# A change to a kernel

A Trainium2 kernel in Tile for eight cores. Each change is traced through the code before it is run; then its result is given, and at the end why.

## The reference

~~~python
import numpy as np
import jax
import jax.numpy as jnp
def _softmax(x, axis=-1):
    return jax.nn.softmax(x, axis=axis)
def _gelu(x):
    return jax.nn.gelu(x, approximate=True)
def _silu(x):
    return jax.nn.silu(x)
def _sigmoid(x):
    return jax.nn.sigmoid(x)
def _layernorm(x, axis=-1, eps=1e-5):
    m = jnp.mean(x, axis=axis, keepdims=True)
    v = jnp.var(x, axis=axis, keepdims=True)
    return (x - m) / jnp.sqrt(v + eps)
def _scatter_add(tgt, idx, src, axis=0):
    return tgt.at[idx].add(src)
def _segment_sum(src, seg, n):
    return jax.ops.segment_sum(src, seg, n)
kernel_name = 'mk_conv_preact_d1_conv_nchw128_13a5b9'
def setup_float32(seed: int = 0):
    np.random.seed(seed)
    _w = jnp.asarray
    def _rec_inputs():
        import jax
        import jax.numpy as jnp
        _gk = jax.random.key(0)
        x = -0.0003929 + 0.9999 * jax.random.normal(jax.random.fold_in(_gk, 1), (2, 128, 256, 256), jnp.float32)
        return x
    x = _rec_inputs()
    def _L0_conv_setup():
        import jax, jax.numpy as jnp
        import numpy as np
        H, N, LMAX, KCH = (128, 64, 256, 2)
        def _ssm_kernel(A_re, A_im, C_re, C_im, log_dt, L):
            A = A_re + 1j * A_im
            C = C_re + 1j * C_im
            dt = jnp.exp(log_dt)
            dtA = dt[:, None] * A
            K = C * (jnp.exp(dtA) - 1.0) / A
            vand = jnp.exp(dtA[:, :, None] * jnp.arange(L, dtype=dtA.real.dtype))
            return 2.0 * jnp.einsum('chn,hnl->chl', K, vand).real
        def _bidir_pad(k, L_in):
            k0, k1 = (k[:1], k[1:])
            fwd = jnp.pad(k0, ((0, 0), (0, 0), (0, L_in)))
            bwd = jnp.pad(k1[..., ::-1], ((0, 0), (0, 0), (L_in, 0)))
            return fwd + bwd
        key = jax.random.key(0)
        ks = jax.random.split(key, 8)
        B, L1, L2 = (2, 256, 256)
        u = jax.random.normal(ks[0], (B, H, L1, L2), jnp.float32)
        D = jax.random.normal(ks[1], (1, H), jnp.float32)
        def kparams(k_c, k_ci, k_dt):
            A_re = -0.5 * jnp.ones((H, N), jnp.float32)
            A_im = jnp.pi * jnp.broadcast_to(jnp.arange(N, dtype=jnp.float32), (H, N))
            C_re = jax.random.normal(k_c, (KCH, H, N), jnp.float32) * 0.5 ** 0.5
            C_im = jax.random.normal(k_ci, (KCH, H, N), jnp.float32) * 0.5 ** 0.5
            log_dt = jax.random.uniform(k_dt, (H,), jnp.float32, minval=np.log(0.001), maxval=np.log(0.1))
            return (A_re, A_im, C_re, C_im, log_dt)
        A_re0, A_im0, C_re0, C_im0, log_dt0 = kparams(ks[2], ks[3], ks[4])
        A_re1, A_im1, C_re1, C_im1, log_dt1 = kparams(ks[5], ks[6], ks[7])
        return {'u': u, 'D': D, 'A_re0': A_re0, 'A_im0': A_im0, 'C_re0': C_re0, 'C_im0': C_im0, 'log_dt0': log_dt0, 'A_re1': A_re1, 'A_im1': A_im1, 'C_re1': C_re1, 'C_im1': C_im1, 'log_dt1': log_dt1}
    _L0_conv_all = _L0_conv_setup()
    _L0_conv_in = {k: v for k, v in _L0_conv_all.items() if k in ('D', 'A_re0', 'A_im0', 'C_re0', 'C_im0', 'log_dt0', 'A_re1', 'A_im1', 'C_re1', 'C_im1', 'log_dt1', )}
    del _L0_conv_all
    return {
        "x": x,
        "L0_conv_D": _L0_conv_in["D"],
        "L0_conv_A_re0": _L0_conv_in["A_re0"],
        "L0_conv_A_im0": _L0_conv_in["A_im0"],
        "L0_conv_C_re0": _L0_conv_in["C_re0"],
        "L0_conv_C_im0": _L0_conv_in["C_im0"],
        "L0_conv_log_dt0": _L0_conv_in["log_dt0"],
        "L0_conv_A_re1": _L0_conv_in["A_re1"],
        "L0_conv_A_im1": _L0_conv_in["A_im1"],
        "L0_conv_C_re1": _L0_conv_in["C_re1"],
        "L0_conv_C_im1": _L0_conv_in["C_im1"],
        "L0_conv_log_dt1": _L0_conv_in["log_dt1"],
    }
def reference_float32(x, L0_conv_D, L0_conv_A_re0, L0_conv_A_im0, L0_conv_C_re0, L0_conv_C_im0, L0_conv_log_dt0, L0_conv_A_re1, L0_conv_A_im1, L0_conv_C_re1, L0_conv_C_im1, L0_conv_log_dt1):
    import jax
    import jax.numpy as jnp
    def _L0_conv_ref(u, D, A_re0, A_im0, C_re0, C_im0, log_dt0, A_re1, A_im1, C_re1, C_im1, log_dt1):
        import jax, jax.numpy as jnp
        import numpy as np
        H, N, LMAX, KCH = (128, 64, 256, 2)
        def _ssm_kernel(A_re, A_im, C_re, C_im, log_dt, L):
            A = A_re + 1j * A_im
            C = C_re + 1j * C_im
            dt = jnp.exp(log_dt)
            dtA = dt[:, None] * A
            K = C * (jnp.exp(dtA) - 1.0) / A
            vand = jnp.exp(dtA[:, :, None] * jnp.arange(L, dtype=dtA.real.dtype))
            return 2.0 * jnp.einsum('chn,hnl->chl', K, vand).real
        def _bidir_pad(k, L_in):
            k0, k1 = (k[:1], k[1:])
            fwd = jnp.pad(k0, ((0, 0), (0, 0), (0, L_in)))
            bwd = jnp.pad(k1[..., ::-1], ((0, 0), (0, 0), (L_in, 0)))
            return fwd + bwd
        B, _, L1, L2 = u.shape
        Lk1, Lk2 = (min(L1, LMAX), min(L2, LMAX))
        k1 = _bidir_pad(_ssm_kernel(A_re0, A_im0, C_re0, C_im0, log_dt0, Lk1), L1)
        k2 = _bidir_pad(_ssm_kernel(A_re1, A_im1, C_re1, C_im1, log_dt1, Lk2), L2)
        P1, P2 = (L1 + Lk1, L2 + Lk2)
        u_f = jnp.fft.rfftn(u, s=(P1, P2), axes=(-2, -1))
        kf1 = jnp.fft.fft(k1, n=P1, axis=-1)
        kf2 = jnp.fft.rfft(k2, n=P2, axis=-1)
        k_f = jnp.einsum('chm,chn->chmn', kf1, kf2)
        y_f = jnp.einsum('bhmn,chmn->bchmn', u_f, k_f)
        y = jnp.fft.irfftn(y_f, s=(P1, P2), axes=(-2, -1))[..., :L1, :L2]
        y = y + jnp.einsum('bhxy,ch->bchxy', u, D)
        return y.reshape(B, -1, L1, L2)
    def _gn(v, G=32, eps=1e-5):
        B_, C_, H_, W_ = v.shape
        g = v.reshape(B_, G, C_ // G, H_, W_)
        m = jnp.mean(g, axis=(2, 3, 4), keepdims=True)
        s = jnp.var(g, axis=(2, 3, 4), keepdims=True)
        return ((g - m) / jnp.sqrt(s + eps)).reshape(v.shape)
    def _ln_c(v, eps=1e-6):
        m = jnp.mean(v, axis=1, keepdims=True)
        s = jnp.var(v, axis=1, keepdims=True)
        return (v - m) / jnp.sqrt(s + eps)
    def _ln_t(v, eps=1e-5):
        m = jnp.mean(v, axis=-1, keepdims=True)
        s = jnp.var(v, axis=-1, keepdims=True)
        return (v - m) / jnp.sqrt(s + eps)
    def _to_tokens(v):
        B_, C_, H_, W_ = v.shape
        return v.reshape(B_, C_, H_ * W_).transpose(0, 2, 1)
    def _from_tokens(t, like):
        B_, C_, H_, W_ = like.shape
        return t.transpose(0, 2, 1).reshape(B_, C_, H_, W_)
    x = x + _L0_conv_ref(_gn(x), L0_conv_D, L0_conv_A_re0, L0_conv_A_im0, L0_conv_C_re0, L0_conv_C_im0, L0_conv_log_dt0, L0_conv_A_re1, L0_conv_A_im1, L0_conv_C_re1, L0_conv_C_im1, L0_conv_log_dt1)
    return x
_drawn_inputs = setup_float32
def setup_float32(seed=0):
    import zlib
    import numpy as np
    out = dict(_drawn_inputs(seed))
    spreads = {'L0_conv_A_re0': (-0.5, 0.2), 'L0_conv_A_re1': (-0.5, 0.2)}
    factors = {}
    for name, (base, spread) in spreads.items():
        noise = np.random.default_rng([zlib.crc32(name.encode()), seed]).standard_normal(out[name].shape)
        drawn = base * np.exp(spread * noise) if base else spread * noise
        out[name] = jnp.asarray(drawn.astype(out[name].dtype))
    for name, factor in factors.items():
        out[name] = (out[name] * factor).astype(out[name].dtype)
    return out
def setup_inputs():
    return {k: jnp.asarray(v).astype(jnp.bfloat16) for k, v in setup_float32(0).items()}
def reference(**inputs):
    out = reference_float32(**{k: v.astype(jnp.float32) for k, v in inputs.items()})
    return jax.tree.map(lambda v: v.astype(jnp.bfloat16), out)
~~~

## The kernel

This version passes the check below.

~~~python
import math
import concourse.bass as bass
from concourse import mybir
from concourse.kernels.custom_comms.operand import get_peer_info
from concourse.libnrt import PhysicalAddress, logical_to_physical_core_id
BF = mybir.dt.bfloat16
F32 = mybir.dt.float32
I32 = mybir.dt.int32
A = mybir.AluOpType
ACTF = mybir.ActivationFunctionType
MAGIC = float(1.5 * 2**23)
PI2 = 2.0 * math.pi
S = 3
NCH = 8
FIRST = (1, 1, 2)
def input_shard_spec():
    ch = ("core_a", "core_b", "hbm")
    spec = {"x": (None, ch, None, None), "L0_conv_D": (None, ch)}
    for k in "01":
        spec["L0_conv_A_re" + k] = (ch, None)
        spec["L0_conv_A_im" + k] = (ch, None)
        spec["L0_conv_C_re" + k] = (None, ch, None)
        spec["L0_conv_C_im" + k] = (None, ch, None)
        spec["L0_conv_log_dt" + k] = (ch,)
    return spec
def pieces(k):
    sizes = FIRST if k == 0 else (4,)
    lo = 0
    for n in sizes:
        yield lo, lo + n
        lo += n
def rev(ap, start, count):
    return bass.AP(ap.tensor, ap.offset + start * ap.ap[1][0], [list(ap.ap[0]), [-ap.ap[1][0], count]])
def bc(ap, dims):
    return bass.AP(ap.tensor, ap.offset, [list(ap.ap[0])] + [list(d) for d in dims])
def kernel(tc, ins, outs):
    nc = tc.nc
    out = outs[0]
    ins = {n: h[tuple(slice(None) for _ in h.shape)] for n, h in ins.items()}
    x = ins["x"]
    ov = out.rearrange("b c (p q) w -> p b c (q w)", p=128)
    xv = x.rearrange("b c (p q) w -> p b c (q w)", p=128)
    with (
        tc.sbuf_pool(name="const", bufs=1) as cp,
        tc.sbuf_pool(name="prep", bufs=1) as pp,
        tc.sbuf_pool(name="work", bufs=3) as wp,
        tc.tile_pool(name="scr", bufs=1, space=bass.MemoryType.DRAM) as dp,
        tc.psum_pool(name="psp", bufs=1) as psp,
        tc.psum_pool(name="pst", bufs=2) as pst,
        tc.psum_pool(name="psw", bufs=1) as psw,
        tc.psum_pool(name="psz", bufs=2) as psz,
        tc.psum_pool(name="psy", bufs=2) as psy,
    ):
        X = [cp.tile([128, 4, 512], BF, name=f"X{k}") for k in range(NCH)]
        O = [cp.tile([128, 4, 512], BF, name=f"O{k}") for k in range(NCH)]
        R = cp.tile([128, 7, S, 4, 512], BF, name="R")
        V_, S_, P_, G_ = nc.vector, nc.scalar, nc.tensor, nc.gpsimd
        nf = len(FIRST)
        shared = tc.collective(replica_groups=[list(range(8))], shared_outs=[R[:]], sems=7 * (S + nf - 1) + S)
        cc = shared.__enter__()
        order = tc.manual_schedule(
            engines={
                mybir.EngineType.PE,
                mybir.EngineType.DVE,
                mybir.EngineType.Activation,
                mybir.EngineType.SP,
                mybir.EngineType.Pool,
            }
        )
        order.__enter__()
        S_.preload_act_table(ACTF.Exp)
        idle = cp.tile([128, 256], BF, name="idle")
        V_.memset(idle[:], 0.0)
        ident = cp.tile([64, 64], BF, name="ident")
        V_.memset(ident[:], 0.0)
        li = cp.tile([128, 40], I32, name="li")
        spare = psw.tile([128, 256], F32, name="spare")
        def warm(n):
            for _ in range(n):
                P_.matmul(spare[:], idle[:, 0:128], idle[:], start=True, stop=True)
        pA = cp.tile([16, 2, 2, 64], BF, name="pA")
        pC = cp.tile([32, 2, 2, 64], BF, name="pC")
        ldt = cp.tile([128, 2, 16], BF, name="ldt")
        Db = cp.tile([128, 16], BF, name="Db")
        def load_x(k):
            g, b = k // 2, k % 2
            nc.sync.dma_start(out=X[k][:], in_=xv[:, b, 4 * g : 4 * g + 4])
        for k in range(2):
            nc.sync.dma_start(out=pA[:, 1, k], in_=ins[f"L0_conv_A_im{k}"])
            S_.dma_start(out=pA[:, 0, k], in_=ins[f"L0_conv_A_re{k}"])
            G_.dma_start(out=ldt[:, k], in_=ins[f"L0_conv_log_dt{k}"].partition_broadcast(128))
        for k in range(2):
            nc.sync.dma_start(out=pC[:, 1, k], in_=ins[f"L0_conv_C_im{k}"].rearrange("d h n -> (d h) n"))
            S_.dma_start(out=pC[:, 0, k], in_=ins[f"L0_conv_C_re{k}"].rearrange("d h n -> (d h) n"))
        G_.affine_select(
            out=ident[:], in_=ident[:], compare_op=A.not_equal, fill=1.0, base=0, pattern=[[-1, 64]], channel_multiplier=1
        )
        G_.iota(li[:, 0:8], pattern=[[32, 8]], base=0, channel_multiplier=0)
        G_.iota(li[:, 8:40], pattern=[[1, 32]], base=0, channel_multiplier=0)
        G_.dma_start(out=Db[:], in_=ins["L0_conv_D"].rearrange("o h -> (o h)").partition_broadcast(128))
        for k in range(5):
            load_x(k)
        warm(14)
        power = cp.tile([128, 1], F32, name="power")
        V_.memset(power[:], -0.5)
        L = cp.tile([128, 40], F32, name="L")
        phi = cp.tile([128, 5], F32, name="phi")
        for half, vals in enumerate(((0.25, 0.5, 0.25, 0.25, 0.0), (0.5, -0.25, 0.0, 0.25, 0.0))):
            for j, v in enumerate(vals):
                V_.memset(phi[64 * half : 64 * half + 64, j : j + 1], v)
        ones = cp.tile([128, 128], F32, name="ones")
        V_.memset(ones[:], 1.0 / (128.0 * 2048.0))
        column = cp.tile([128, 1], BF, name="column")
        V_.memset(column[:], 1.0)
        V_.tensor_copy(L[:], li[:])
        PTA = pst.tile([128, 2, 4, 2, 4], F32, name="PTA", tag="tb")
        PTC = pst.tile([128, 4, 4, 2, 4], F32, name="PTC", tag="tb")
        halves = [slice(0, 64), slice(64, 128)]
        for rows in halves:
            for j in range(2):
                for k in range(2):
                    P_.matmul(PTA[rows, j, :, k, :], pA[:, j, k], ident[0:16, 0:16], start=True, stop=True)
        for rows in halves:
            for j in range(2):
                for k in range(2):
                    P_.matmul(PTC[rows, 2 * j : 2 * j + 2, :, k, :], pC[:, j, k], ident[0:32, 0:32], start=True, stop=True)
        warm(7)
        dt = cp.tile([128, 32], F32, name="dt")
        S_.activation(
            dt[:].rearrange("p (g k h) -> p k g h", g=4, k=2), ldt[:].rearrange("p k (g h) -> p k g h", g=4), ACTF.Exp
        )
        PA = cp.tile([128, 2, 32], F32, name="PA")
        PC = cp.tile([128, 4, 32], F32, name="PC")
        ar = cp.tile([128, 32], F32, name="ar")
        at = cp.tile([128, 32], F32, name="at")
        V_.tensor_copy(PA[:], PTA[:].rearrange("p j g k h -> p j (g k h)"))
        V_.tensor_tensor(ar[:], PA[:, 0], dt[:], A.mult)
        XE = [pp.tile([128, 8, 40], F32, name=f"xe{g}") for g in range(4)]
        SB = [pp.tile([128, 144 if g == 0 else 128], F32, name=f"sb{g}") for g in range(4)]
        SV = [pp.tile([128, 8, 32], F32, name=f"sv{g}") for g in range(4)]
        E1 = cp.tile([128, 32], F32, name="E1")
        S_.activation(E1[:], ar[:], ACTF.Exp)
        def amplitudes(g, engine):
            xl = XE[g]
            engine.tensor_tensor(xl[:], bc(ar[:, 8 * g :], [[1, 8], [0, 40]]), bc(L[:], [[0, 8], [1, 40]]), A.mult)
            S_.activation(xl[:], xl[:], ACTF.Exp)
        def phases(g):
            e8 = at[:, 8 * g :]
            n = 144 if g == 0 else 128
            ya = pp.tile([128, 8, 8], F32, name=f"ya{g}", tag="ya", bufs=2)
            ta = pp.tile([128, 144], F32, name=f"ta{g}", tag="ta", bufs=2)
            yb = pp.tile([128, 8, 32], F32, name=f"yb{g}", tag="yb", bufs=2)
            tv = yb[:].rearrange("p e b -> p (e b)")
            ra = pp.tile([128, 144], F32, name=f"ra{g}", tag="ra")
            rv = pp.tile([128, 256], F32, name=f"rv{g}", tag="rv")
            V_.tensor_tensor(ya[:], bc(e8, [[1, 8], [0, 8]]), bc(L[:], [[0, 8], [1, 8]]), A.mult)
            V_.tensor_tensor(yb[:], bc(e8, [[1, 8], [0, 32]]), bc(L[:, 8:40], [[0, 8], [1, 32]]), A.mult)
            V_.tensor_tensor(
                ta[:, 0:128].rearrange("p (v e a) -> p v e a", v=2, e=8),
                bc(ya[:], [[0, 2], [8, 8], [1, 8]]),
                bc(phi[:], [[1, 2], [0, 8], [0, 8]]),
                A.add,
            )
            if g == 0:
                one_step(ta[:, 128:144], 0, 8)
            V_.tensor_scalar(tv, tv, phi[:, 2:3], None, A.add)
            V_.tensor_scalar(ra[:, 0:n], ta[:, 0:n], MAGIC, MAGIC, A.add, A.subtract)
            V_.tensor_scalar(rv[:], tv, MAGIC, MAGIC, A.add, A.subtract)
            V_.tensor_tensor(ra[:, 0:n], ta[:, 0:n], ra[:, 0:n], A.subtract)
            if g == 0:
                V_.reciprocal(inv[:, :, 0:8], inv[:, :, 0:8])
            V_.tensor_tensor(rv[:], tv, rv[:], A.subtract)
            S_.activation(SB[g][:], ra[:, 0:n], ACTF.Sin, scale=PI2)
            S_.activation(SV[g][:].rearrange("p e b -> p (e b)"), rv[:], ACTF.Sin, scale=PI2)
        def one_step(dst, lo, n):
            V_.tensor_tensor(
                dst.rearrange("p (v e) -> p v e", v=2),
                bc(at[:, lo:], [[0, 2], [1, n]]),
                bc(phi[:, 3:5], [[1, 2], [0, n]]),
                A.add,
            )
        V_.scalar_tensor_tensor(at[:], PA[:, 1], 1.0 / PI2, dt[:], A.mult, A.mult)
        amplitudes(0, G_)
        S_.preload_act_table(ACTF.Sin)
        def small(name, n=1):
            return cp.tile([128, n, 32], F32, name=name)
        sq, inv, wv, q1, q2, Gv = small("sq", 2), small("inv"), small("wv", 2), small("q1", 4), small("q2", 4), small("Gv", 4)
        ec, h1, h2 = small("ec", 2), small("h1", 4), small("h2", 4)
        K = small("K", 4)
        G_.tensor_tensor(sq[:], PA[:], PA[:], A.mult)
        G_.tensor_tensor(inv[:, 0], sq[:, 0], sq[:, 1], A.add)
        def ratios(lo, n):
            e = slice(lo, lo + n)
            G_.tensor_tensor(wv[:, :, e], PA[:, :, e], bc(inv[:, 0, lo:], [[0, 2], [1, n]]), A.mult)
            G_.tensor_tensor(q1[:, :, e], PC[:, :, e], bc(wv[:, 0, lo:], [[0, 4], [1, n]]), A.mult)
            G_.tensor_tensor(q2[:, :, e], PC[:, :, e], bc(wv[:, 1, lo:], [[0, 4], [1, n]]), A.mult)
            G_.tensor_tensor(Gv[:, 0:2, e], q1[:, 0:2, e], q2[:, 2:4, e], A.add)
            G_.tensor_tensor(Gv[:, 2:4, e], q1[:, 2:4, e], q2[:, 0:2, e], A.subtract)
        def step_factor(engine, lo, n, turn):
            e = slice(lo, lo + n)
            engine.tensor_tensor(
                ec[:, :, e], turn.rearrange("p (v e) -> p v e", v=2), bc(E1[:, lo:], [[0, 2], [1, n]]), A.mult
            )
            yield
            engine.tensor_scalar(ec[:, 0, e], ec[:, 0, e], 1.0, None, A.subtract)
            engine.tensor_tensor(h2[:, :, e], Gv[:, :, e], bc(ec[:, 1, lo:], [[0, 4], [1, n]]), A.mult)
            engine.tensor_tensor(h1[:, :, e], Gv[:, :, e], bc(ec[:, 0, lo:], [[0, 4], [1, n]]), A.mult)
            yield
            engine.tensor_tensor(K[:, 0:2, e], h1[:, 0:2, e], h2[:, 2:4, e], A.subtract)
            engine.tensor_tensor(K[:, 2:4, e], h1[:, 2:4, e], h2[:, 0:2, e], A.add)
            yield
        phases(0)
        V_.tensor_scalar(PC[:], PTC[:].rearrange("p j g k h -> p j (g k h)"), 2.0, None, A.mult)
        ratios(0, 8)
        XN, ends = {}, {}
        def stats(k):
            g = k // 2
            mv = wp.tile([128, 2], F32, name=f"mv{k}", tag="mv")
            st = wp.tile([128, 4], F32, name=f"st{k}", tag="st")
            sc = wp.tile([128, 2, 4], F32, name=f"sc{k}", tag="sc")
            sp = psp.tile([128, 4], F32, name=f"sp{k}", tag="sp")
            XN[k] = wp.tile([128, 4, 512], BF, name=f"xn{k}", tag="xn", bufs=2)
            def squares():
                S_.activation(O[k][:], X[k][:], ACTF.Square, accum_out=mv[:, 1:2])
            def sums():
                for i in range(16):
                    c, w = divmod(i, 4)
                    P_.matmul(sp[:, 0:1], X[k][:, c, 128 * w : 128 * w + 128], column[:], start=i == 0, stop=i == 15)
                V_.tensor_copy(mv[:, 0:1], sp[:, 0:1])
            def total():
                P_.matmul(sp[:, 2:4], ones[:], mv[:], start=True, stop=True)
                V_.tensor_copy(st[:, 0:2], sp[:, 2:4])
                V_.tensor_tensor(st[:, 2:3], st[:, 0:1], st[:, 0:1], A.mult)
                V_.tensor_tensor(st[:, 3:4], st[:, 1:2], st[:, 2:3], A.subtract)
                V_.tensor_scalar(st[:, 3:4], st[:, 3:4], 0.0, 1e-5, A.max, A.add)
            def root():
                v, y, w = st[:, 3:4], st[:, 1:2], st[:, 2:3]
                if k < 2:
                    G_.tensor_tensor(y, v, power[:], A.pow)
                    return
                yi = y.bitcast(I32)
                V_.tensor_scalar(yi, v.bitcast(I32), 1, None, A.logical_shift_right)
                V_.tensor_scalar(yi, yi, -1, 0x5F3759DF, A.mult, A.add)
                for _ in range(3):
                    V_.scalar_tensor_tensor(w, y, v, y, A.mult, A.mult)
                    V_.tensor_scalar(w, w, -0.5, 1.5, A.mult, A.add)
                    V_.tensor_tensor(y, y, w, A.mult)
            def scales():
                V_.scalar_tensor_tensor(st[:, 2:3], st[:, 0:1], -1.0, st[:, 1:2], A.mult, A.mult)
                d4 = Db[:, 4 * g : 4 * g + 4]
                V_.tensor_scalar(sc[:, 0], d4, st[:, 1:2], 1.0, A.mult, A.add)
                V_.tensor_scalar(sc[:, 1], d4, st[:, 2:3], None, A.mult)
            def normal(c):
                cs = slice(c, c + 1) if k == 0 else slice(0, 4)
                V_.tensor_scalar(XN[k][:, cs], X[k][:, cs], st[:, 1:2], st[:, 2:3], A.mult, A.add)
            def skip(c):
                lo, hi = sc[:, 0, c : c + 1], sc[:, 1, c : c + 1]
                S_.activation(O[k][:, c], X[k][:, c], ACTF.Identity, bias=hi, scale=lo)
            return dict(squares=squares, sums=sums, total=total, root=root, scales=scales, normal=normal, skip=skip)
        first = stats(0)
        first["squares"]()
        first["sums"]()
        def backwards(ap, n):
            return bass.AP(ap.tensor, ap.offset + n - 1, [list(ap.ap[0]), [-1, n]])
        KS = {}
        def taps(g):
            xe, sb, sv = XE[g], SB[g], SV[g]
            own = step_factor(V_, 0, 8, sb[:, 128:144]) if g == 0 else iter(())
            next(own, None)
            V_.tensor_tensor(
                sb[:, 0:128].rearrange("p (v e a) -> p v e a", v=2, e=8),
                sb[:, 0:128].rearrange("p (v e a) -> p v e a", v=2, e=8),
                bc(xe[:], [[0, 2], [40, 8], [1, 8]]),
                A.mult,
            )
            next(own, None)
            V_.tensor_tensor(sv[:], sv[:], xe[:, :, 8:40], A.mult)
            next(own, None)
            M = pp.tile([128, 2, 8, 8], F32, name=f"M{g}", tag="M", bufs=2)
            t = pp.tile([128, 2, 8, 8], F32, name=f"t{g}", tag="t", bufs=2)
            for c in range(2):
                for dst, part in ((M, 0), (t, 1)):
                    first, way = (7, -1) if c == 0 else (0, 1)
                    V_.tensor_tensor(
                        dst[:, c],
                        bc(K[:, 2 * part + c, 8 * g :], [[1, 8], [0, 8]]),
                        bc(sb[:, 64 * part + first :], [[8, 8], [way, 8]]),
                        A.mult,
                    )
            V_.tensor_tensor(M[:], M[:], t[:], A.add)
            KS[g] = pp.tile([8, 8, 2, 32], BF, name=f"ks{g}", tag="ks", bufs=2)
            kp = [pst.tile([8, 4, 2, 32], F32, name=f"kp{g}{v}", tag="tb") for v in range(2)]
            for e in range(8):
                P_.matmul(kp[e // 4][:, e % 4, 0], M[:, 0, e], backwards(sv[:, e], 32), start=True, stop=True)
                P_.matmul(kp[e // 4][:, e % 4, 1], M[:, 1, e], sv[:, e], start=True, stop=True)
            yield
            for v in range(2):
                S_.activation(KS[g][:].rearrange("a (h v) c b -> a v h c b", v=2)[:, v], kp[v][:], ACTF.Copy)
            yield
        T = {}
        def toeplitz(g, queue):
            scr = dp.tile([8, 512], BF, name=f"scr{g}")
            queue.dma_start(out=scr[:].rearrange("e (c a b) -> a e c b", c=2, a=8), in_=KS[g][:])
            parts = ((0, 1), (1, 3)) if g == 0 else ((0, 4),)
            for lo, n in parts:
                t = cp.tile([128, n, 2, 258], BF, name=f"T{g}{lo}")
                for c in range(n):
                    T[4 * g + lo + c] = t[:, c, 0], t[:, c, 1]
                queue.dma_start(
                    out=t[:].rearrange("p h v f -> p (h v) f")[:, :, 0:257],
                    in_=bass.AP(scr[:].tensor, scr[:].offset + 1024 * lo, [[2, 128], [512, 2 * n], [1, 257]]),
                )
        def gather(k):
            def rsem(r, i):
                return cc.sems[(r - 1) * (S + nf - 1) + (k % S if i == 0 else S + i - 1)]
            credit = cc.sems[7 * (S + nf - 1) :]
            b, g, s = k % 2, k // 2, k % S
            for arm in tc.SwitchCoreId([mybir.EngineType.Pool, mybir.EngineType.SP], n=128):
                rank = arm.logical % 8
                base = arm.logical - rank
                def pa(r):
                    phys = logical_to_physical_core_id(base + r, arm.node_id_4, trn_type="TRN2")
                    return PhysicalAddress.from_phys(phys, node_id=arm.pa.node_id)
                if rank == 0:
                    if k == 0:
                        cc.wait_entry_barrier(synchronizes=[R[:]])
                    for i, (lo, hi) in enumerate(pieces(k)):
                        nc.sync.dma_start(out=ov[:, b, 4 * g + lo : 4 * g + hi], in_=O[k][:, lo:hi])
                        for r in range(1, 8):
                            slot = R[:, r - 1, s, lo:hi]
                            n = get_peer_info(pa(r), arm.pa).peer_dma_mask.bit_count()
                            cc.wait_inc(rsem(r, i), n, acquire=[slot])
                            ch = 16 * r + 4 * g
                            nc.sync.dma_start(out=ov[:, b, ch + lo : ch + hi], in_=slot)
                    if 0 <= k - 1 < NCH - S:
                        for r in range(1, 8):
                            to = get_peer_info(arm.pa, pa(r))
                            one = to.peer_dma_mask & -to.peer_dma_mask
                            cc.remote_sem_update(
                                credit[(k - 1) % S],
                                pid=to.peer_pid,
                                routing_id=to.peer_routing_id,
                                dma_engine_mask=one,
                                release=[R[:, r - 1, (k - 1) % S]],
                            )
                else:
                    to = get_peer_info(arm.pa, pa(0))
                    if k >= S:
                        cc.wait_inc(credit[s], 1, block_collective=True)
                    for i, (lo, hi) in enumerate(pieces(k)):
                        cc.remote_dma(
                            R[:, rank - 1, s, lo:hi],
                            O[k][:, lo:hi],
                            remote_sem=rsem(rank, i),
                            pid=to.peer_pid,
                            routing_id=to.peer_routing_id,
                            dma_engine_mask=to.peer_dma_mask,
                        )
        def rows_pass(n):
            k, c = divmod(n, 4)
            t1, xi = T[4 * (k // 2) + c][0], XN[k][:, c]
            z = psz.tile([128, 2, 256], F32, name=f"z{n}", tag="z")
            for cq in range(2):
                for rq in range(2):
                    lhs = bass.AP(xi.tensor, xi.offset + 256 * rq + cq, [list(xi.ap[0]), [2, 128]])
                    P_.matmul(z[:, cq], lhs, rev(t1, 255 + rq, 256), start=rq == 0, stop=rq == 1)
            zs = wp.tile([128, 2, 256], BF, name=f"zs{n}", tag="zs")
            ends[2] = S_.activation(zs[:], z[:], ACTF.Copy)
            return zs
        def columns_pass(n, zs):
            k, c = divmod(n, 4)
            t2 = T[4 * (k // 2) + c][1]
            y = psy.tile([128, 2, 256], F32, name=f"y{n}", tag="y")
            for iq in range(2):
                for cq in range(2):
                    zi = zs[:, cq]
                    lhs = bass.AP(zi.tensor, zi.offset + iq, [list(zi.ap[0]), [2, 128]])
                    ends[1] = P_.matmul(y[:, iq], lhs, rev(t2, 255 + cq, 256), start=cq == 0, stop=cq == 1)
            ends[0] = V_.tensor_tensor(O[k][:, c], y[:].rearrange("p q w -> p (q w)"), O[k][:, c], A.add)
        def convs(k, between=None):
            held = None
            for c in range(4):
                n = 4 * k + c
                zs = rows_pass(n)
                if held:
                    columns_pass(*held)
                held = n, zs
                if between:
                    between(c)
            columns_pass(*held)
        warm(30)
        one = taps(0)
        next(one)
        rest = cp.tile([128, 2, 48], F32, name="rest")
        turn = cp.tile([128, 48], F32, name="turn")
        one_step(rest[:, 0], 8, 24)
        V_.tensor_scalar(rest[:, 1], rest[:, 0], MAGIC, MAGIC, A.add, A.subtract)
        V_.reciprocal(inv[:, :, 8:32], inv[:, :, 8:32])
        V_.tensor_tensor(rest[:, 1], rest[:, 0], rest[:, 1], A.subtract)
        S_.activation(turn[:], rest[:, 1], ACTF.Sin, scale=PI2)
        next(one)
        toeplitz(0, nc.sync)
        for k in range(5, NCH):
            load_x(k)
        S_.preload_act_table(ACTF.Exp)
        for g in range(1, 4):
            amplitudes(g, G_)
        S_.preload_act_table(ACTF.Sin)
        ratios(8, 24)
        for _ in step_factor(G_, 8, 24, turn[:]):
            pass
        phases(1)
        first["total"]()
        first["root"]()
        warm(24)
        first["scales"]()
        for c in range(4):
            first["normal"](c)
        first["skip"](0)
        second = stats(1)
        def between(c):
            if c == 1:
                two = taps(1)
                next(two)
                first["skip"](1)
                next(two)
                toeplitz(1, G_)
            elif c:
                first["skip"](c)
        convs(0, between)
        behind = [ends[j].ins for j in range(3)]
        gather(0)
        second["squares"]()
        second["sums"]()
        second["total"]()
        second["root"]()
        second["scales"]()
        second["normal"](0)
        second["skip"](0)
        convs(1, lambda c: second["skip"](c + 1) if c < 3 else None)
        order.__exit__(None, None, None)
        with tc.issue_after(behind[0]), tc.issue_after(behind[1]), tc.issue_after(behind[2]):
            gather(1)
            for k in range(2, NCH):
                one = stats(k)
                for name in ("squares", "sums", "total", "root", "scales"):
                    one[name]()
                one["normal"](0)
                for c in range(4):
                    one["skip"](c)
                if k < 4:
                    phases(k)
                    for _ in taps(k):
                        pass
                    toeplitz(k, G_)
                convs(k)
                gather(k)
        shared.__exit__(None, None, None)
~~~

## The check

Each version is built for the chip and then run in the instruction-level simulator with its race detector on. The run must end, and the outputs must be finite and agree with the reference within bounds. A version can fail by a data race, a semaphore race, a deadlock, NaN or inf, wrong values, a read of memory that it has not written, or a refusal by the build. The simulator fills memory that was never written with NaN and refuses most reads of bytes that still belong to an earlier tile. Tile gives a tile its slot at its first write; tiles of one tag take their slots in the order in which the code first writes them, while other ready work may be reordered; a deadlock over slots is found when the kernel is built.

## Change 1, to the kernel above

~~~diff
--- before.py
+++ after.py
@@ -82,25 +82,26 @@
         pC = cp.tile([32, 2, 2, 64], BF, name="pC")
         ldt = cp.tile([128, 2, 16], BF, name="ldt")
         Db = cp.tile([128, 16], BF, name="Db")
-        def load_x(k):
+        def load_x(k, queue=nc.sync):
             g, b = k // 2, k % 2
-            nc.sync.dma_start(out=X[k][:], in_=xv[:, b, 4 * g : 4 * g + 4])
+            queue.dma_start(out=X[k][:], in_=xv[:, b, 4 * g : 4 * g + 4])
         for k in range(2):
             nc.sync.dma_start(out=pA[:, 1, k], in_=ins[f"L0_conv_A_im{k}"])
             S_.dma_start(out=pA[:, 0, k], in_=ins[f"L0_conv_A_re{k}"])
-            G_.dma_start(out=ldt[:, k], in_=ins[f"L0_conv_log_dt{k}"].partition_broadcast(128))
-        for k in range(2):
-            nc.sync.dma_start(out=pC[:, 1, k], in_=ins[f"L0_conv_C_im{k}"].rearrange("d h n -> (d h) n"))
-            S_.dma_start(out=pC[:, 0, k], in_=ins[f"L0_conv_C_re{k}"].rearrange("d h n -> (d h) n"))
+        for k, queue in enumerate((nc.sync, G_)):
+            queue.dma_start(out=ldt[:, k], in_=ins[f"L0_conv_log_dt{k}"].partition_broadcast(128))
+        for j, k, queue in ((0, 0, S_), (1, 0, nc.sync), (0, 1, S_), (1, 1, G_)):
+            queue.dma_start(
+                out=pC[:, j, k], in_=ins[f"L0_conv_C_{'im' if j else 're'}{k}"].rearrange("d h n -> (d h) n")
+            )
         G_.affine_select(
             out=ident[:], in_=ident[:], compare_op=A.not_equal, fill=1.0, base=0, pattern=[[-1, 64]], channel_multiplier=1
         )
         G_.iota(li[:, 0:8], pattern=[[32, 8]], base=0, channel_multiplier=0)
         G_.iota(li[:, 8:40], pattern=[[1, 32]], base=0, channel_multiplier=0)
         G_.dma_start(out=Db[:], in_=ins["L0_conv_D"].rearrange("o h -> (o h)").partition_broadcast(128))
-        for k in range(5):
+        for k in range(4):
             load_x(k)
-        warm(14)
         power = cp.tile([128, 1], F32, name="power")
         V_.memset(power[:], -0.5)
         L = cp.tile([128, 40], F32, name="L")
@@ -163,6 +164,7 @@
             )
             if g == 0:
                 one_step(ta[:, 128:144], 0, 8)
+                V_.tensor_scalar(PC[:], PTC[:].rearrange("p j g k h -> p j (g k h)"), 2.0, None, A.mult)
             V_.tensor_scalar(tv, tv, phi[:, 2:3], None, A.add)
             V_.tensor_scalar(ra[:, 0:n], ta[:, 0:n], MAGIC, MAGIC, A.add, A.subtract)
             V_.tensor_scalar(rv[:], tv, MAGIC, MAGIC, A.add, A.subtract)
@@ -210,7 +212,6 @@
             engine.tensor_tensor(K[:, 2:4, e], h1[:, 2:4, e], h2[:, 0:2, e], A.add)
             yield
         phases(0)
-        V_.tensor_scalar(PC[:], PTC[:].rearrange("p j g k h -> p j (g k h)"), 2.0, None, A.mult)
         ratios(0, 8)
         XN, ends = {}, {}
         def stats(k):
@@ -255,6 +256,9 @@
                 V_.tensor_scalar(XN[k][:, cs], X[k][:, cs], st[:, 1:2], st[:, 2:3], A.mult, A.add)
             def skip(c):
                 lo, hi = sc[:, 0, c : c + 1], sc[:, 1, c : c + 1]
+                if k == 0 and c == 0:
+                    V_.tensor_scalar(O[k][:, c], X[k][:, c], lo, hi, A.mult, A.add)
+                    return
                 S_.activation(O[k][:, c], X[k][:, c], ACTF.Identity, bias=hi, scale=lo)
             return dict(squares=squares, sums=sums, total=total, root=root, scales=scales, normal=normal, skip=skip)
         first = stats(0)
@@ -288,6 +292,7 @@
                         A.mult,
                     )
             V_.tensor_tensor(M[:], M[:], t[:], A.add)
+            yield
             KS[g] = pp.tile([8, 8, 2, 32], BF, name=f"ks{g}", tag="ks", bufs=2)
             kp = [pst.tile([8, 4, 2, 32], F32, name=f"kp{g}{v}", tag="tb") for v in range(2)]
             for e in range(8):
@@ -301,6 +306,7 @@
         def toeplitz(g, queue):
             scr = dp.tile([8, 512], BF, name=f"scr{g}")
             queue.dma_start(out=scr[:].rearrange("e (c a b) -> a e c b", c=2, a=8), in_=KS[g][:])
+            yield
             parts = ((0, 1), (1, 3)) if g == 0 else ((0, 4),)
             for lo, n in parts:
                 t = cp.tile([128, n, 2, 258], BF, name=f"T{g}{lo}")
@@ -310,11 +316,12 @@
                     out=t[:].rearrange("p h v f -> p (h v) f")[:, :, 0:257],
                     in_=bass.AP(scr[:].tensor, scr[:].offset + 1024 * lo, [[2, 128], [512, 2 * n], [1, 257]]),
                 )
-        def gather(k):
+        def gather(k, which=range(nf)):
             def rsem(r, i):
                 return cc.sems[(r - 1) * (S + nf - 1) + (k % S if i == 0 else S + i - 1)]
             credit = cc.sems[7 * (S + nf - 1) :]
             b, g, s = k % 2, k // 2, k % S
+            travel = [(i, lo, hi) for i, (lo, hi) in enumerate(pieces(k)) if i in which]
             for arm in tc.SwitchCoreId([mybir.EngineType.Pool, mybir.EngineType.SP], n=128):
                 rank = arm.logical % 8
                 base = arm.logical - rank
@@ -322,9 +329,9 @@
                     phys = logical_to_physical_core_id(base + r, arm.node_id_4, trn_type="TRN2")
                     return PhysicalAddress.from_phys(phys, node_id=arm.pa.node_id)
                 if rank == 0:
-                    if k == 0:
+                    if k == 0 and 0 in which:
                         cc.wait_entry_barrier(synchronizes=[R[:]])
-                    for i, (lo, hi) in enumerate(pieces(k)):
+                    for i, lo, hi in travel:
                         nc.sync.dma_start(out=ov[:, b, 4 * g + lo : 4 * g + hi], in_=O[k][:, lo:hi])
                         for r in range(1, 8):
                             slot = R[:, r - 1, s, lo:hi]
@@ -347,7 +354,7 @@
                     to = get_peer_info(arm.pa, pa(0))
                     if k >= S:
                         cc.wait_inc(credit[s], 1, block_collective=True)
-                    for i, (lo, hi) in enumerate(pieces(k)):
+                    for i, lo, hi in travel:
                         cc.remote_dma(
                             R[:, rank - 1, s, lo:hi],
                             O[k][:, lo:hi],
@@ -385,10 +392,13 @@
                 if held:
                     columns_pass(*held)
                 held = n, zs
+                if n == 0:
+                    columns_pass(*held)
+                    held = None
                 if between:
                     between(c)
             columns_pass(*held)
-        warm(30)
+        warm(10)
         one = taps(0)
         next(one)
         rest = cp.tile([128, 2, 48], F32, name="rest")
@@ -399,39 +409,51 @@
         V_.tensor_tensor(rest[:, 1], rest[:, 0], rest[:, 1], A.subtract)
         S_.activation(turn[:], rest[:, 1], ACTF.Sin, scale=PI2)
         next(one)
-        toeplitz(0, nc.sync)
-        for k in range(5, NCH):
-            load_x(k)
+        next(one)
+        load = toeplitz(0, nc.sync)
+        next(load)
+        load_x(4)
+        next(load, None)
+        load_x(5)
+        load_x(6)
         S_.preload_act_table(ACTF.Exp)
         for g in range(1, 4):
             amplitudes(g, G_)
         S_.preload_act_table(ACTF.Sin)
         ratios(8, 24)
+        first["total"]()
+        first["root"]()
         for _ in step_factor(G_, 8, 24, turn[:]):
             pass
         phases(1)
-        first["total"]()
-        first["root"]()
-        warm(24)
+        warm(10)
+        second = stats(1)
+        second["sums"]()
+        warm(10)
         first["scales"]()
-        for c in range(4):
+        first["normal"](0)
+        first["skip"](0)
+        for c in range(1, 4):
             first["normal"](c)
-        first["skip"](0)
-        second = stats(1)
+        two = taps(1)
+        next(two)
+        late = toeplitz(1, G_)
         def between(c):
-            if c == 1:
-                two = taps(1)
+            if c == 0:
                 next(two)
-                first["skip"](1)
                 next(two)
-                toeplitz(1, G_)
-            elif c:
-                first["skip"](c)
+                gather(0, (0,))
+                load_x(7, G_)
+                next(late)
+                next(late, None)
+            if c == 2:
+                gather(0, (1,))
+            if c < 3:
+                first["skip"](c + 1)
         convs(0, between)
         behind = [ends[j].ins for j in range(3)]
-        gather(0)
+        gather(0, (2,))
         second["squares"]()
-        second["sums"]()
         second["total"]()
         second["root"]()
         second["scales"]()
@@ -452,7 +474,8 @@
                     phases(k)
                     for _ in taps(k):
                         pass
-                    toeplitz(k, G_)
+                    for _ in toeplitz(k, G_):
+                        pass
                 convs(k)
                 gather(k)
         shared.__exit__(None, None, None)
~~~

### Trace

1. Hunks in diff order.
- `load_x` gains a queue argument.
- `ldt[:,1]` moves to SP. `pC[:,1,1]` moves to Pool.
- Four X loads are issued at first, and `warm(14)` goes.
- The `PC` copy from `PTC` moves into `phases(0)`.
- `skip(0)` of chunk 0 moves to the Vector engine.
- `taps` gains a third yield, and `toeplitz` becomes a generator.
- `gather` takes `which`.
- `convs` runs the column pass of n=0 at once.
- The main sequence is reordered: `total`/`root` earlier, `second["sums"]` earlier, `taps(1)` earlier, `gather(0)` in three parts, `load_x(7)` on Pool. The loop drains `toeplitz`.

2. Input loads. Is every byte still written?
- `ldt`: k=0 on SP and k=1 on Pool.
- `pC`: the tuples (0,0), (1,0), (0,1), (1,1) cover all four [32,64] blocks. j=1 selects `im`, as the old lines did.
- X: 0..3, then 4, 5, 6 on SP, then 7 with `load_x(7, G_)`. All eight are written before `stats(k)` reads them; X[7] is read only in the loop.
- None of these DMAs casts, accumulates or transposes, so any of the three issuers may carry them. Order between queues does not matter, because each reader waits for its own completion.

3. `warm(14)` removed. It wrote only `spare`, which nothing reads. `idle` is still memset before `warm(7)`, so no wait or first write is lost.

4. `PC` moved. It follows `one_step` in `phases(0)`, and its operands `PC` and `PTC` are made before that call. `ratios(0, 8)` on Pool reads `PC` after `phases(0)`. Could the Vector engine block on something behind itself? `PTC` needs the `pC` DMAs and `ident`. `ident` needs a Vector memset issued far earlier and the Pool `affine_select`, which sits behind two DMA issues. There is no cycle. The instruction has one PSUM input and an fp32 SBUF output, which is legal.

5. `skip(0)` on the Vector engine: `V_.tensor_scalar(O[k][:, c], X[k][:, c], lo, hi, A.mult, A.add)`. The inputs are bf16 [128,512] in SBUF, with two [128,1] fp32 scalars. The Trainium skill's VectorE page requires two pointer scalars to share a dtype, and both come from `sc`, F32. The result is x*lo+hi, equal to Identity with scale=lo and bias=hi. `squares` earlier wrote junk into O[0] from ACT. That is a write-after-write across engines on a tracked tile, and `total`, which needs the `mv[:,1:2]` that `squares` produces, already precedes it. It holds.

6. Yields of `taps`. There are now three: after M, after the matmuls, after the KS copy.
- `one`: the first `next` gives M0, the next two (after `turn`) give kp0 and KS[0]. `toeplitz(0)` then reads KS[0].
- `two`: one `next` before `convs(0)`, two in `between(0)`, giving M1, kp1 and KS[1]. `next(late)` follows.
- The loop's `for _ in taps(k)` drains all three.
- The name `first` inside `taps` is local, so the outer dictionary survives for `between`.

7. `toeplitz` generator. Creating `late` early runs nothing, so KS[1] is not looked up until `next(late)`, which is after KS[1] exists. `next(load, None)` runs the two T loads for g=0, so T[0..3] are filled before `rows_pass(0)`. The last DRAM element read for (1,3) is 1024+254+2560+256=4094, under 4096. `scr` is read after its write within one tracked DRAM tile.

8. Slots.
- Tag `tb`, 2 slots: before the loop PTA, PTC, kp00, kp01, kp10, kp11. kp00/kp01 need the PA and PC copies, both issued before. kp1 needs the KS[0] copies on ACT, issued long before `between(0)`.
- Tag `sp`, 1 slot: `second["sums"]` first writes sp1 after `first["total"]`, whose copy of `sp[:, 2:4]` is the last reader of sp0. That copy stands ahead in the Vector queue and waits only on PE work ahead of the sums.
- sp2 comes after `second["total"]`.
- `mv`/`st`/`sc` have 3 slots. M and t have 2. XN has 2, for chunks 0 and 1.
- `spare` has its own bank, so the added `warm` calls clear no other group's bits.

9. Is `mv[:,1:2]` of chunk 1 ready? `second["squares"]` still precedes `second["total"]`; the sums copy fills `mv[:,0:1]` earlier. Both columns are written before the ones matmul.

10. Cross-engine order around `root`. Pool now runs amplitudes multiplies, `ratios(8,24)`, `root`, `step_factor`. `root` waits for the `total` copies on Vector, issued before `phases(1)`. `step_factor` needs `turn` and `E1`, both earlier on ACT. Vector then runs `phases(1)`, the sums copy, `scales` (waits on `root`), normals, and `taps(1)` (waits on K from Pool). Neither Pool instruction needs a later Vector one, so there is no cycle. `ratios(8,24)` reads the reciprocal of `inv[:, :, 8:32]`, issued earlier.

11. `convs(0)` by hand.
- c=0: rows 0, columns 0, held None; `between(0)` does KS[1], gather piece 0, X[7], T[4..7], skip(1).
- c=1: rows 1, held=1; skip(2).
- c=2: rows 2, columns 1, held=2; gather piece 1, skip(3).
- c=3: rows 3, columns 2; nothing more in `between`.
- End: columns 3, then piece 2.
- `FIRST` = (1,1,2) gives pieces [0,1), [1,2), [2,4). Each column's skip precedes its add: skip(0) before the call, skip(1) before columns 1, skip(2) before columns 2, skip(3) before columns 3. Each piece follows its adds.
- For k≥1, held is never None at the tail, and n==0 never recurs. `ends[0..2]` are set by the last passes, so `behind` is valid.

12. Could skip(1) on ACT race with the piece-0 transfer out of O[0]? The transfer reads `O[k][:, 0:1]`, the skip writes column 1: disjoint bytes.

13. Semaphores. `rsem(r, i)` keeps index i from `enumerate` before the filter, so k=0 uses offsets 0, 3, 4 as before, each waited once. For k>0 only i=0 exists, inside `range(3)`. The explicit `cc.wait_entry_barrier` call on rank 0 runs only with piece 0, ahead of all waits on R. Credits are untouched: k=0 yields k-1=-1, no send, and `k >= S` is false. Slot 0 is released at `gather(1)` after all three pieces' stores.

14. Could SP on rank 0 stall something peers need? SP waits on peers' pieces, but loads 4 to 6 and T[0..3] were issued earlier, X[7] and T[4..7] are on Pool, and peers depend on rank 0 only through readiness and credits. How the builder joins Pool and SP around a core switch, or sends ready signals, is not in the printed lines. Even a join would only delay Pool, as peers' piece 0 needs nothing from rank 0's Pool work after it.

15. Weighing. No fault was found. The riskiest new access is the early send of `O[k][:, lo:hi]` for piece 0 in mid-convolution. It is closed by `if n == 0: columns_pass(*held)`, which puts the add ahead of `gather(0, (0,))`. What remains is unseen behaviour of three core switches inside the manual schedule. The version should pass.

Verdict before the run: it passes the check (chance of passing: 84 in 100).

### Result

The version passed the check.

## Why change 1 passed

A near version gave wrong values:

~~~text
AssertionError: relative error 2.073456e-01 > 2e-2
assert 0.20734563512733245 < 0.02
~~~

From that version to this one:

~~~diff
--- before.py
+++ after.py
@@ -446,6 +446,7 @@
                 load_x(7, G_)
                 next(late)
+                next(late, None)
+            if c == 2:
                 gather(0, (1,))
-                next(late, None)
             if c < 3:
                 first["skip"](c + 1)
~~~

The easiest place to break was the early sending of chunk 0 in pieces. `FIRST` is (1, 1, 2), so piece 1 is column 1 of `O[0]`. That column holds the scratch output of `squares` until `skip(1)` overwrites it, and it is final only after `columns_pass(1)` adds into it.

In `convs(0)`, `skip(1)` is issued at the end of `between(0)`, and column pass 1 runs at c=2 before `between(2)`. The lines `if c == 2:` and `gather(0, (1,))` therefore place the read after both writes.

The near version called `gather(0, (1,))` inside the c == 0 branch, ahead of `first["skip"](1)`. Both the core 0 store and the peers' `remote_dma` then read squared inputs, and the later writes merely wait for those reads. That is ordered and finite, hence no race, only `relative error 2.073456e-01 > 2e-2`. By the code, 8 of 256 output planes are affected, one per core. Moving `next(late, None)` only changes when `T[4..7]` load, and they are not read before chunk 2.

The deciding rule comes from the code: a transfer carries what program order has written so far. Piece 0 is protected by the column pass at `n == 0`, and piece 2 by following `convs`.

The trace in hindsight. One line is false: step 1 says that `ldt[:,1]` moves to SP, but `for k, queue in enumerate((nc.sync, G_))` moves `ldt[:, 0]` to SP and leaves `ldt[:, 1]` on Pool, as step 2 states; nothing later rests on the slip. Step 11 decided it: running `convs(0)` by hand put skip(1) and columns 1 before gather piece 1, exactly the order that the near version broke. Step 15 named piece 0 as the riskiest access; the near run shows piece 1 was as exposed, and step 11 had closed it. The offsets 0, 3, 4 of step 13 and the 4094 of step 7 recount correctly. Step 14 rested on left-out lines for the core switch and ready signals; the pass settles that doubt for the simulator. A run on a chip: not run.

To carry over. When a transfer is split and moved earlier into a loop, list for each piece the last write to its slice in program order, including scratch contents the buffer held before, and check that the send follows it.
